# A change to a kernel

A Trainium2 kernel in raw Bass. Each change is traced through the code before it is run; then its result is given, and at the end why.

## The inputs

From the reference program:

~~~python
kernel_name = 'mk_gnn_resnorm_d4_gnn_r16_92e58b'
~~~

The reference program's inputs, by name, type and shape:

~~~text
x: float32 [12500, 64]
src: int32 [400000]
dst: int32 [400000]
edge_type_2: int32 [400000]
edge_weight: float32 [400000]
edge_weight_n2: float32 [400000]
L0_gnn_relation_emb: float32 [2, 64]
L0_gnn_att_w: float32 [128, 1]
L0_gnn_att_b: float32 [1]
L0_gnn_W_w: float32 [64, 64]
L0_gnn_W_b: float32 [64]
L1_gnn_W: float32 [64, 64]
L1_gnn_b: float32 [64]
~~~

## The kernel

This version passes the check below. Parts that the changes do not touch are left out, as marked.

~~~python
import concourse.bass as bass
from concourse import mybir
from concourse.alu_op_type import AluOpType as ALU
from contextlib import ExitStack
F32, I32, I16, BF16 = mybir.dt.float32, mybir.dt.int32, mybir.dt.int16, mybir.dt.bfloat16
ACT = mybir.ActivationFunctionType
AX = mybir.AxisListType
ds = bass.ds
P = 128
N, F, E = 12500, 64, 400000
C = E // P
GC = 5
NG = C // GC
Q = 125
CQ = C // Q
HQ = CQ // GC
GE = GC * P
T = (N + P - 1) // P
NP = T * P
LAST = N - (T - 1) * P
BT_ = 7
NB = T // BT_
BN = BT_ * P
KEYS = 2 * NP
ROWS = KEYS + P
EPS = 1e-5
NTAB = 3
XW = F + 1
CD = 1350
NT = (C - CD) // GC
G0 = CD // GC
D = 5
DT = D * T
WD = 64
WC = 96
FAR = 65536.0
NOWHERE = 1048576.0
R = 6
OHR = 3
BR = 10
PSD = 3
FZ = 4
C0 = 1000
G00 = C0 // GC
NT0 = NG - G00
MSGS = 2
IDXS = 4
UZ = 5
PARTS = [(0, 200, (5,), 4), (200, 300, (3, 2), 4), (300, 500, (2, 2, 1), 4), (500, 700, (1, 1, 1, 1, 1), 3),
         (700, 1050, (1, 1, 1, 1, 1), 4), (1050, CD, (1, 1, 1, 1, 1), D)]
BLOCKS = [(g + sum(parts[:i]), k) for a, b, parts, _ in PARTS for g in range(a, b, GC) for i, k in enumerate(parts)]
NBLK = len(BLOCKS)
BLOCK_OF = [b for b, (_, k) in enumerate(BLOCKS) for _ in range(k)]
def rows_of(c):
    return next((d for _, b, _, d in PARTS if c < b), WD)
ROWS_OF = [rows_of(c) for c, _ in BLOCKS]
NB0 = BLOCK_OF[C0 - 1] + 1
def segments(blocks_n, width):
    first, base = [], None
    for b in range(blocks_n):
        at = N * (BLOCKS[b][0] / C) ** 2
        if base is None or at - base > width - D - 6:
            first.append(b)
            base = at
    return first + [blocks_n], [s for s, (a, z) in enumerate(zip(first, first[1:] + [blocks_n])) for _ in range(a, z)]
SEGS, SEG_OF = segments(NBLK, WC)
NSEG = len(SEGS) - 1
SEGS0, SEG_OF0 = segments(NB0, WD)
NS0 = len(SEGS0) - 1
def slots(seg_of, block_cost, zone_cost, zones_per, slots_n, first):
    blocks_n, segs_n = len(seg_of), seg_of[-1] + 1
    per = (sum(block_cost) + segs_n * zones_per * zone_cost) / (slots_n - 6 - first)
    blocks, zones = [0], [0]
    b = z = 0
    spent = 0.0
    for n in range(slots_n):
        due = per * (n + 1 - first)
        while spent < due and z < segs_n * zones_per and b and z < zones_per * (seg_of[b - 1] + 1) and \
                (b == blocks_n or seg_of[b] != seg_of[b - 1]) and b == blocks[-1]:
            z += 1
            spent += zone_cost
        while spent < due and b < blocks_n and (b == 0 or seg_of[b] == seg_of[b - 1] or
                                                (z == zones_per * seg_of[b] and b == blocks[-1])):
            b += 1
            spent += block_cost[b - 1]
        blocks.append(b)
        zones.append(z)
    assert b == blocks_n and z == segs_n * zones_per
    return blocks, zones
BLOCK_END, ZONE_END = slots(SEG_OF, [max(0.17 * k * d, 0.1 * k * d + 0.16 * d) for (_, k), d in zip(BLOCKS, ROWS_OF)],
                            25.0 / FZ, FZ, NT, 0)
NU = -(-T // 4)
BLOCK0_END, ZONE0_END = slots(SEG_OF0, [0.13 * k * d + 0.24 * d for (_, k), d in zip(BLOCKS[:NB0], ROWS_OF)],
                              11.0, NU // UZ, NT0, 8)
def gathered(l, n):
    per_layer = (NT - n % R + R - 1) // R
    return (l * per_layer + n // R + 1) * 16 * GC
def padded(n):
    return -(-n // 8) * 8
ND, ND0, NTT = padded(NBLK), padded(NB0), padded(NT)
NCB = CD - C0
XB_AT = [min(n for n in range(NT0) if BLOCK0_END[n + 1] > SEGS0[s_]) for s_ in range(NS0)]
def landed(n):
    return [16 * (1 + len(range(k, n, NTAB))) for k in range(NTAB)]
def xw_loads(n):
    return 16 * sum(GC if G00 + m < G0 else 1 for m in range(n % 2, n + 1, 2))
SLICES = [(0, 32), (32, 64), (64, 84), (84, T)]
ZONES = [(0, 25), (25, 50), (50, 74), (74, T)]
def program(nc, x, src, dst, edge_type_2, edge_weight, edge_weight_n2, rel, att_w, att_b, W0, b0, W1, b1, out):
    ctx = ExitStack()
    with ctx:
        def sb(name, shape, dt=F32):
            return ctx.enter_context(nc.sbuf_tensor(name, shape, dt))
        def sem(name):
            return ctx.enter_context(nc.semaphore(name))
        tables = [nc.dram_tensor(f"table{k}", (ROWS, F), F32, kind="Internal").ap() for k in range(NTAB)]
        xt = [nc.dram_tensor(f"xt{l}", (NP, F), F32, kind="Internal").ap() for l in range(3)]
        key_rows = nc.dram_tensor("key_rows", (NG, GE), I16, kind="Internal").ap()
        cmin_d = nc.dram_tensor("cmin_d", (1, C), I32, kind="Internal").ap()
        base_d = nc.dram_tensor("base_d", (1, C), F32, kind="Internal").ap()
        bad_d = nc.dram_tensor("bad_d", (E,), F32, kind="Internal").ap()
        nbad_d = nc.dram_tensor("nbad_d", (1, 4 * NG), I32, kind="Internal").ap()
        nq_d = nc.dram_tensor("nq_d", (1, Q), F32, kind="Internal").ap()
        w_d = nc.dram_tensor("w_d", (2, P, C), F32, kind="Internal").ap()
        src_i = sb("src_i", [P, C], I32)
        dst_l = sb("dst_l", [P, C])
        big = sb("big", [P, 2 * CQ * P + 2 * C])
        y = big[:, 0:2 * CQ * P]
        w1_c, w12_c = (big[:, 2 * CQ * P + k * C:2 * CQ * P + (k + 1) * C] for k in range(2))
        dinfo = sb("dinfo", [1, ND + ND0 + NTT + 32 + 32 + padded(NCB)], I16)
        xs = sb("xs", [P, T * XW])
        acc = sb("acc", [P, NP])
        arena = sb("arena", [P, 11700])
        key_f = arena[:, 0:C]
        same = arena[:, 3125:3765].bitcast(BF16)
        oh = arena[:, 3765:4085].bitcast(BF16)
# ... lines 137 to 149 left out
        GW = GC * XW
        gbuf = arena[:, 0:R * GW]
        OW = GC * WD
# ... lines 153 to 172 left out
        zero_c = sb("zero_c", [P, 1])
# ... lines 174 to 210 left out
        segb0, boff0 = (arena[0:1, rows0 + k * ND0:rows0 + k * ND0 + NB0] for k in range(2))
        gmin = arena[0:1, rows0 + 2 * ND0:rows0 + 2 * ND0 + NT]
        rows1 = rows0 + 2 * ND0 + NTT
        sbase, sbase0 = arena[0:1, rows1:rows1 + NSEG], arena[0:1, rows1 + 32:rows1 + 32 + NS0]
        nq_row = stat[0:1, 0:Q]
        offs_i, offs0_i, cols_i, bases_i, bases0_i, cbase_i = (
            dinfo[:, sum(m[:k]):sum(m[:k + 1])] for m in [(ND, ND0, NTT, 32, 32, padded(NCB))] for k in range(6))
        si = y[:, 0:CD].bitcast(I32)
        badr = r_src
        kd = dst_l[:, 0:CD]
        nslo = src_i[:, 0:CD].bitcast(F32)
        nkt = key_f[:, 0:C0]
        dense = big[:, 0:WC * T]
        w_l = w12_c
        win = big[:, 0:2 * WD * T]
        stage = [big[:, 2 * CQ * P + p * NTAB * BN:2 * CQ * P + (p + 1) * NTAB * BN] for p in range(2)]
        ps = ctx.enter_context(nc.psum_tensor("ps", [P, 4096], F32))
        BK = 512
        ps_bt = ps[0:WD, 0:GE]
        ps_m = ps[:, 2 * BK:2 * BK + GC * F]
        ps_pair = [ps[:, (3 + 2 * p) * BK:(5 + 2 * p) * BK] for p in range(2)]
        ps_tr0 = [ps[:, (3 + p) * BK:(4 + p) * BK] for p in range(2)]
        ps_s = [ps[:, (5 + p) * BK:(6 + p) * BK] for p in range(2)]
        ps_d = [ps[:, k * BK:k * BK + DT] for k in range(PSD)]
        ps_w = [ps[:, (3 + p) * BK:(3 + p) * BK + WD] for p in range(2)]
        ps_f = ps[:, 5 * BK:5 * BK + WC]
        ps_x = ps[:, 6 * BK:6 * BK + P]
        iota_p = ps[:, 7 * BK:7 * BK + DT]
        ps_T = ps[0:F, 0:BN]
        ps_B = [ps[:, (2 + p) * BK:(2 + p) * BK + BT_ * F] for p in range(2)]
# ... lines 241 to 271 left out
        flush_done, cleared, f_add = ([sem(f"{n}{l}") for l in range(3)] for n in ("flush_done", "cleared", "f_add"))
# ... lines 273 to 275 left out
        lo_step = sem("lo_step")
# ... lines 277 to 284 left out
        block = ctx.enter_context(nc.Block())
        def wait_alone(eng, sem_, value):
            eng.wait_ge(sem_, value)
            if not isinstance(value, int):
                eng.sem_inc(passed, 1)
        class Row:
            def __init__(self, eng, nm, row, most):
                self.eng, self.row, self.most = eng, row, most
                self.r = [eng.alloc_register(f"{nm}{k}") for k in range(8)]
            def value(self, i):
                if i % 8 == 0:
                    self.eng.load(self.r, self.row[:, i:i + 8])
                return self.eng.snap(self.r[i % 8], min_val=0, max_val=self.most)
        class Fix:
            def __init__(self, eng, nm):
                self.eng = eng
                self.r = [eng.alloc_register(f"{nm}{k}") for k in range(4)]
                self.n = eng.alloc_register(f"{nm}_n")
            def total(self):
                self.eng.load(self.r, tot_i[0:1, 0:4])
                return self.eng.snap(self.r[0], min_val=0, max_val=E)
            def group(self, g):
                self.eng.load(self.r, badg[:, ds(g * 4, 4)])
                return self.eng.snap(self.r[0], min_val=0, max_val=GE)
            def next(self):
                self.eng.reg_add(self.n, self.n, 1)
                return self.eng.snap(self.n, min_val=1, max_val=3 * C)
        x3 = xs[:, :].rearrange("p (j f) -> p j f", f=XW)
        def bc(ap, n, m):
            return ap.unsqueeze(2).to_broadcast([ap.shape[0], n, m])
        def columns(a):
            return a.rearrange("p (q t) -> p t q", t=CQ)
# ... lines 317 to 319 left out
        def ps_tr(b):
            return ps[:, (b % 4) * BK:(b % 4) * BK + 4 * Q].rearrange("p (t q) -> p t q", q=Q)
        def evacuated(b):
            return [(b + 1) // 2, b // 2]
        def evacuate(eng, copy, which, b0, b1):
            for b in range(b0, b1):
                if b % 2 == which:
                    a, t, n = batches[b]
                    eng.wait_ge(tr_done, b + 1)
                    copy(columns(lists[a][1][:, :])[:, t:t + n, :], ps_tr(b)[:, 0:n, :]).then_inc(ev[which], 1)
# ... lines 330 to 332 left out
            def rows(a):
                return a.rearrange("(q e) -> q e", q=Q)
# ... lines 335 to 547 left out
        def _(act):
# ... lines 549 to 557 left out
            def codes(i):
                if i >= BR // GC:
                    act.wait_ge(blk0_sum, BLOCK_OF[(i - BR // GC) * GC + GC - 1] + 1)
                r = i * GC % BR
                for k in range(GC):
                    ins = act.activation(lo0[:, (r + k) * 2 * P:(r + k + 1) * 2 * P], iota2[:, :], ACT.Abs,
                                         bias=nkt[:, i * GC + k:i * GC + k + 1])
                ins.then_inc(lo0_step, 1)
                act.wait_ge(lo0_step, i + 1)
                at = lo0[:, r * 2 * P:(r + GC) * 2 * P]
                act.activation(at, at, ACT.Relu, bias=1.0, scale=-1.0).then_inc(lo0_done, 1)
            def codes_up_to(i, added):
                while i < C0 // GC and (i < BR // GC or BLOCK_OF[(i - BR // GC) * GC + GC - 1] < added):
                    codes(i)
                    i += 1
                return i
            def turned(u):
                act.wait_ge(at_ps, u + 1)
                if u >= 2:
                    act.wait_ge(s_sum, u - 1)
                w = min(4, T - u % NU * 4) * P
                act.copy(at_sb[u % 2][:, 0:w], ps_tr0[u % 2][:, 0:w]).then_inc(at_done, 1)
            def zone_clear0(z):
                i = z % (NU // UZ) * UZ * 4
                at = win[:, i * P:min(i + UZ * 4, T) * P]
                act.copy(at, zero_c[:, :].to_broadcast([P, at.shape[1]])).then_inc(cleared0, 1)
            code = 0
            for n in range(NT0):
# ... lines 586 to 588 left out
                kw = rows_of((G00 + n) * GC)
                act.copy(bts[0:kw, :], ps_bt[0:kw, :]).then_inc(bts_done, 1)
                for z in range(ZONE0_END[n], ZONE0_END[n + 1]):
                    for u in range(z * UZ, (z + 1) * UZ):
# ... lines 593 to 604 left out
                o = n % MSGS * GC * F
                act.copy(msg[:, o:o + GC * F], ps_m).then_inc(msg_done, 1)
            for t in range(2):
                act.wait_ge(att_z, 1)
                act.activation(att[:, t * T:(t + 1) * T], zatt[:, :], ACT.Sigmoid,
                               bias=relc[:, t:t + 1]).then_inc(att_c, 1)
            for b in range(NB):
                act.wait_ge(zt_ps[0], b + 1)
                act.copy(zT[0], ps_T).then_inc(zt_sb[0], 1)
                act.wait_ge(hb_done, b + 1)
                act.activation(hb, hb, ACT.Tanh).then_inc(th_done, 1)
            def square(k, b):
                act.wait_ge(cen_done, k * NB + b + 1)
                if b >= 2:
                    act.wait_ge(var_done, k * NB + b - 1)
                act.activation(squares[k][b % 2], y[:, b * BT_ * F:(b + 1) * BT_ * F], ACT.Square).then_inc(sq_done, 1)
            def root(k):
                act.wait_ge(var_done, (k + 1) * NB)
                act.activation(stat[:, T:2 * T], stat[:, T:2 * T], ACT.Sqrt, bias=epsc[:, 0:1],
                               scale=1.0 / F).then_inc(sd_done, 1)
            for b in range(NB):
                square(0, b)
            root(0)
            def clear(s_, l):
                for z, (lo, hi) in enumerate(ZONES):
                    act.wait_ge(flush_done[l], s_ * FZ + z + 1)
                    act.copy(dense[:, lo * WC:hi * WC],
                             zero_c[:, :].to_broadcast([P, (hi - lo) * WC])).then_inc(cleared[l], 1)
            steps = 0
            for l in range(3):
                weight = [None, w_l, w_l][l]
                lo_l = los.bitcast(BF16) if l == 0 else los
                if l:
                    act.wait_ge(w_back, l * 16)
                cleared_s = 0
                for i in range(CD // GC):
                    while cleared_s < NSEG - 1 and i > -(-BLOCKS[SEGS[cleared_s + 1]][0] // GC):
                        clear(cleared_s, l)
                        cleared_s += 1
                    if i >= BR // GC:
                        act.wait_ge(blk_sum[l], BLOCK_OF[(i - BR // GC) * GC + GC - 1] + 1)
                    if i >= 1:
                        act.wait_ge(lo_done[l], i)
                    o = (i * GC % BR) * P
                    for k in range(GC):
                        ins = act.activation(lo_d[:, k * P:(k + 1) * P], iota_f[:, 0:P], ACT.Abs,
                                             bias=nslo[:, i * GC + k:i * GC + k + 1])
                    ins.then_inc(lo_step, 1)
                    steps += 1
                    act.wait_ge(lo_step, steps)
                    if weight is None:
                        act.activation(lo_l[:, o:o + GC * P], lo_d, ACT.Relu, bias=1.0,
                                       scale=-1.0).then_inc(lo_done[l], 1)
                        continue
                    act.activation(lo_d, lo_d, ACT.Relu, bias=1.0, scale=-1.0).then_inc(lo_step, 1)
                    steps += 1
                    act.wait_ge(lo_step, steps)
                    for k in range(GC):
                        ins = act.mul(lo_l[:, o + k * P:o + (k + 1) * P], lo_d[:, k * P:(k + 1) * P],
                                      weight[:, i * GC + k:i * GC + k + 1])
                    ins.then_inc(lo_done[l], 1)
                for s_ in range(cleared_s, NSEG):
                    clear(s_, l)
                for b in range(NB + 1):
                    if l == 0 and b < NB:
                        act.wait_ge(zt_ps[1], b + 1)
                        if b:
                            act.wait_ge(b_done[1], b)
                        act.copy(zT[1], ps_T).then_inc(zt_sb[1], 1)
                    if b:
                        square(l + 1, b - 1)
                root(l + 1)
        @block.tensor
        def _(pe):
            pe.wait_ge(const_done, 4)
            for b, (a, t, n) in enumerate(batches):
# ... lines 681 to 686 left out
                for k in range(n):
                    last = pe.transpose(ps_tr(b)[:, k, :], lists[a][0][:, (t + k) * P:(t + k + 1) * P],
                                        ident[0:Q, 0:Q])
                last.then_inc(tr_done, 1)
            pe.wait_ge(ld_c, 7 * 16)
            for k in range(2):
                last = pe.transpose(ps_O[0][0:F, k * F:(k + 1) * F], w_in[:, k * F:(k + 1) * F], ident[0:F, 0:F])
            last.then_inc(wt_ps, 1)
            pe.wait_ge(ev[0], evacuated(len(batches))[0])
            pe.wait_ge(ev[1], evacuated(len(batches))[1])
            pe.wait_ge(wt_done, 2)
            def block_sums0(b):
# ... lines 699 to 707 left out
                for k in range(parts):
                    r = (c + k) % BR
                    for t in range(2):
                        q = (r * 2 + t) * P
                        last = pe.matmul(ps_pair[b % 2][:, t * BK:t * BK + w], lo0[:, q:q + P],
                                         blk0[:, r * DT:r * DT + w], start=(k == 0), stop=(k == parts - 1),
                                         skip_group_check=True)
                last.then_inc(blk0_sum, 1)
            def turn(u):
                s_, i = u // NU, u % NU
                if i == 0:
                    pe.wait_ge(d0_add, SEGS0[s_ + 1])
                if u >= 2:
                    pe.wait_ge(at_done, u - 1)
                for k in range(min(4, T - 4 * i)):
                    last = pe.transpose(ps_tr0[u % 2][:, k * P:(k + 1) * P], win_x[:, 4 * i + k, :], ident[:, :])
                last.then_inc(at_ps, 1)
            def key_sums(u):
                s_, i = u // NU, u % NU
                pe.wait_ge(at_done, u + 1)
                if i == 0:
                    pe.wait_ge(xb_in[s_ % 2], (s_ // 2 + 1) * 32)
                if u >= 2:
                    pe.wait_ge(s_add, u - 1)
                for k in range(min(4, T - 4 * i)):
                    last = pe.matmul(ps_s[u % 2][:, k * P:(k + 1) * P], at_sb[u % 2][:, k * P:(k + 1) * P], xb[s_ % 2],
                                     start=True, stop=True)
                last.then_inc(s_sum, 1)
# ... lines 736 to 763 left out
            with pe.If(fix.total() > 0):
                pe.wait_ge(f0_row, 16)
                pe.reg_mov(fix.n, 0)
                with pe.Fori(0, NG) as g:
                    with pe.If(fix.group(g) > 0):
                        with pe.Fori(0, GC):
                            wait_alone(pe, f0_same, fix.next())
                            pe.matmul(ps_x[:, 0:F], fsame, frow, start=True, stop=True).then_inc(f0_mm, 1)
                    pe.sem_inc(passed, 1)
            pe.sem_inc(passed, 1)
            pe.wait_ge(wt_done, 3)
            def zpath(l, b, wT, to):
                wait_alone(pe, z_done[l], b + 1)
                for k in range(BT_):
                    last = pe.transpose(ps_T[:, k * P:(k + 1) * P], zb[:, k * F:(k + 1) * F], ident[:, :])
                last.then_inc(zt_ps[l], 1)
                pe.wait_ge(zt_sb[l], b + 1)
                for k in range(BT_):
                    last = pe.matmul(to[:, k * F:(k + 1) * F], zT[l][:, k * P:(k + 1) * P], wT,
                                     start=True, stop=True)
                last.then_inc(b_done[l], 1)
            for b in range(NB):
                zpath(0, b, w0T[:, :], ps_B[0])
            pe.reg_mov(fix.n, 0)
            def fixup(l, M):
                with pe.If(fix.total() > 0):
# ... lines 790 to 792 left out
                    with pe.Fori(0, NG) as g:
                        with pe.If(fix.group(g) > 0):
                            with pe.Fori(0, GC):
                                n = fix.next()
                                with pe.Fori(0, T) as j:
                                    wait_alone(pe, fix_one, pe.snap(n * T + j + 1, min_val=1, max_val=3 * C * T + T))
                                    pe.matmul(ps_x[0:M, :], gbuf[:, 0:M], fix_oh, start=True,
                                              stop=True).then_inc(fix_mm, 1)
                        pe.sem_inc(passed, 1)
                pe.sem_inc(passed, 1)
            for l in range(3):
                M = F + 1 if l == 0 else F
                lo_l = los.bitcast(BF16) if l == 0 else los
                blk_l = blk.bitcast(BF16) if l == 0 else blk
                def block_sums(b, l=l, lo_l=lo_l, blk_l=blk_l):
                    c, parts = BLOCKS[b]
                    pe.wait_ge(lo_done[l], c // GC + 1)
                    pe.wait_ge(blk_done[l], b + 1)
                    if b >= PSD:
                        pe.wait_ge(d_add[l], b - PSD + 1)
                    w = ROWS_OF[b] * T
                    for k in range(parts):
                        r = (c + k) % BR
                        last = pe.matmul(ps_d[b % PSD][:, 0:w], lo_l[:, r * P:(r + 1) * P], blk_l[:, r * DT:r * DT + w],
                                         start=(k == 0), stop=(k == parts - 1))
                    last.then_inc(blk_sum[l], 1)
                dv = dense.rearrange("p (s d) -> p s d", s=T)
                def flush_zone(zi, l=l, M=M, dv=dv):
                    s_, z = zi // FZ, zi % FZ
                    if z == 0:
                        pe.wait_ge(d_add[l], SEGS[s_ + 1])
                        if s_:
                            pe.wait_ge(f_add[l], s_)
                    for t in range(*ZONES[z]):
                        last = pe.matmul(ps_f[0:M, :], xs[:, t * XW:t * XW + M], dv[:, t, :], start=(t == 0),
                                         stop=(t == T - 1), skip_group_check=True)
                    last.then_inc(flush_done[l], 1)
                for n in range(NT):
                    for zi in range(ZONE_END[n], ZONE_END[n + 1]):
                        flush_zone(zi)
                    for b in range(BLOCK_END[n], BLOCK_END[n + 1]):
                        block_sums(b)
                    pe.wait_ge(gath[n % R], gathered(l, n))
                    pe.wait_ge(oh_done[l], n + 1)
                    if n >= 2:
                        pe.wait_ge(acc_add[l], n - 1)
                    for k in range(GC):
                        o = (n % R) * GW + k * XW
                        q = (n % OHR) * OW + k * WD
                        last = pe.matmul(ps_w[n % 2][0:M, :], gbuf[:, o:o + M], ohr[:, q:q + WD], start=(k == 0),
                                         stop=(k == GC - 1), skip_group_check=True)
                    last.then_inc(agg_done[l], 1)
                fixup(l, M)
                rhs = w1T[:, :] if l == 0 else ident[0:F, 0:F]
                pe.wait_ge(main_end[l], 1)
                def sums_out(b, l=l, M=M, rhs=rhs):
                    if b >= 2:
                        pe.wait_ge(o_used[l], b - 1)
                    for k in range(BT_):
                        t = b * BT_ + k
                        last = pe.matmul(ps_O[b % 2][:, k * M:(k + 1) * M], acc[0:M, t * P:(t + 1) * P], rhs,
                                         start=True, stop=True)
                    last.then_inc(o_done[l], 1)
                for b in range(NB + 1):
                    if b < NB:
                        sums_out(b)
                    if l == 0 and b:
# ... lines 860 to 863 left out
                        for k in range(BT_):
                            last = pe.transpose(ps_T[:, k * P:(k + 1) * P], own[c % 2][:, k * F:(k + 1) * F],
                                                ident[:, :])
                        last.then_inc(zt_ps[1], 1)
                        pe.wait_ge(zt_sb[1], c + 1)
                        if c >= 2:
                            pe.wait_ge(yl_done, c - 1)
                        for k in range(BT_):
                            last = pe.matmul(ps_B[c % 2][:, k * F:(k + 1) * F], zT[1][:, k * P:(k + 1) * P],
                                             w1T[0:F, 0:F], start=True, stop=True)
                        last.then_inc(b_done[1], 1)
        @block.vector
        def _(dve):
            v = dve
            links = [0]
            def link(ins):
                links[0] += 1
                ins.then_inc(dch, 1)
                v.wait_ge(dch, links[0])
# ... lines 883 to 891 left out
            def per_block(rows, c_view, each):
                b0 = 0
                for c0, c1, parts, _ in PARTS:
                    m = (c1 - c0) // GC
                    r3 = rows[:, b0:b0 + m * len(parts)].rearrange("o (g i) -> o g i", i=len(parts))
                    c3 = c_view[:, c0:c1].rearrange("o (g k) -> o g k", k=GC)
                    for i, k in enumerate(parts):
                        o = sum(parts[:i])
                        each(r3[:, :, i], c3[:, :, o:o + k], m, k)
                    b0 += m * len(parts)
            def least(row, cols, m, k):
                if k == 1:
                    v.tensor_copy(row, cols[:, :, 0])
                else:
                    v.tensor_reduce(row, cols, AX.X, ALU.min)
            def spread_row(row, cols, m, k):
                if k == 1:
                    v.tensor_copy(cols[:, :, 0], row)
                else:
                    v.tensor_copy(cols, bc(row, m, k))
            def spread_bases(row, to, bases, segs):
                for s_ in range(len(segs) - 1):
                    ins = v.tensor_copy(bases[:, s_:s_ + 1], row[:, segs[s_]:segs[s_] + 1])
                link(ins)
                link(v.tensor_scalar(bases, bases, float(N - (WC if segs is SEGS else WD)), None, ALU.min))
                for s_ in range(len(segs) - 1):
                    ins = v.tensor_copy(to[:, segs[s_]:segs[s_ + 1]],
                                        bases[:, s_:s_ + 1].to_broadcast([1, segs[s_ + 1] - segs[s_]]))
                link(ins)
# ... lines 921 to 1000 left out
            def row(ap, m):
                return ap.unsqueeze(1).to_broadcast([P, m, F])
            def dense_codes():
                link(v.tensor_copy(si[:, 0:C0], nkt))
                link(v.tensor_single_scalar(si[:, 0:C0], si[:, 0:C0], 2 * P - 1, ALU.bitwise_and))
                link(v.tensor_single_scalar(nkt, si[:, 0:C0], -1.0, ALU.mult))
                v.sem_inc(codes_done, 1)
            def dense_keys(lo, hi, room):
                rows = rows_of(lo)
                far, tmp = room[:, 0:hi - lo], room[:, hi - lo:2 * (hi - lo)].bitcast(I32)
                at = kd[:, lo:hi]
                link(v.tensor_single_scalar(far, at, 0.0, ALU.is_lt))
                link(v.scalar_tensor_tensor(far, at, float(rows), far, ALU.is_ge, ALU.max))
                link(v.scalar_tensor_tensor(at, far, NOWHERE, at, ALU.mult, ALU.add))
                link(v.tensor_single_scalar(tmp, src_i[:, lo:hi], P.bit_length() - 1, ALU.arith_shift_right))
                link(v.scalar_tensor_tensor(at, tmp, float(rows), at, ALU.mult, ALU.add))
                link(v.tensor_single_scalar(tmp, src_i[:, lo:hi], P - 1, ALU.bitwise_and))
                link(v.tensor_single_scalar(nslo[:, lo:hi], tmp, -1.0, ALU.mult))
            def dense_runs(lo, hi, most):
                cuts = sorted({lo, hi} | {c for _, c, _, _ in PARTS if lo < c < hi})
                return [(c, min(c + most, z)) for a, z in zip(cuts, cuts[1:]) for c in range(a, z, most)]
            def bad_marks():
                link(v.tensor_single_scalar(badr, r_dst, 0.0, ALU.is_lt))
                link(v.scalar_tensor_tensor(badr, r_dst, wlim[:, 0:1], badr, ALU.is_ge, ALU.max))
                v.sem_inc(bad_done, 1)
            def bad_counts():
                link(v.tensor_reduce(nb_q[:, :], badr.rearrange("q (h e) -> q h e", h=HQ), AX.X, ALU.add))
                v.tensor_reduce(nq[:, :], nb_q[:, :], AX.X, ALU.add)
                link(v.tensor_copy(nb_i[:, :].rearrange("q (h w) -> q h w", w=4)[:, :, 0], nb_q[:, :]))
                v.sem_inc(nb_done, 1)
            def bad_total():
                v.wait_ge(nq_l, 16)
                link(v.tensor_reduce(fdst[0:1, :], nq_row, AX.X, ALU.add))
                v.tensor_copy(tot_i[:, :], fdst[0:1, :].to_broadcast([1, 4])).then_inc(tot_done, 1)
            def scores():
                v.wait_ge(ld_c, 7 * 16)
                v.wait_ge(ld_x, 32)
                link(v.tensor_tensor(yv, xv, row(attw[:, 0:F], T), ALU.mult))
                v.tensor_reduce(zatt[:, :], yv, AX.X, ALU.add)
                link(v.tensor_tensor(relb[:, :].rearrange("p (t f) -> p t f", f=F),
                                     relb[:, :].rearrange("p (t f) -> p t f", f=F), row(attw[:, F:2 * F], 2), ALU.mult))
                link(v.tensor_reduce(relc[:, :], relb[:, :].rearrange("p (t f) -> p t f", f=F), AX.X, ALU.add))
                link(v.tensor_scalar(relc[:, :], relc[:, :], attb[:, 0:1], None, ALU.add))
                v.sem_inc(att_z, 1)
            def block_hots0(b):
                c, parts = BLOCKS[b]
                if c + parts > BR:
                    v.wait_ge(blk0_sum, BLOCK_OF[c + parts - 1 - BR] + 1)
                w = ROWS_OF[b] * T
                for k in range(parts):
                    r = (c + k) % BR
                    ins = v.tensor_scalar(blk0[:, r * DT:r * DT + w], iota_p[:, 0:w], kd[:, c + k:c + k + 1], None,
                                          ALU.is_equal)
                ins.then_inc(blk0_done, 1)
            def hots0_up_to(b, added):
                while b < NB0 and (BLOCKS[b][0] + BLOCKS[b][1] <= BR or
                                   BLOCK_OF[BLOCKS[b][0] + BLOCKS[b][1] - 1 - BR] < added):
                    block_hots0(b)
                    b += 1
                return b
            offs0 = Row(v, "dve_z", offs0_i, WD - D)
            win_t = win.rearrange("p (s t d) -> p t s d", s=T, t=2)
            def block_add0(b):
                s_ = SEG_OF0[b]
                if b == SEGS0[s_]:
                    v.wait_ge(cleared0, s_ * (NU // UZ))
                rows = ROWS_OF[b]
                at = win_t[:, :, :, ds(offs0.value(b), rows)]
                if b:
                    v.wait_ge(d0_add, b)
                v.wait_ge(blk0_sum, b + 1)
                new = ps_pair[b % 2].rearrange("p (t c) -> p t c", t=2)[:, :, 0:rows * T]
                v.tensor_tensor(at, at, new.rearrange("p t (s d) -> p t s d", s=T), ALU.add).then_inc(d0_add, 1)
# ... lines 1074 to 1174 left out
            def centre(k, b):
                t = slice(b * BT_, (b + 1) * BT_)
                link(v.tensor_reduce(mean[:, t], yv[:, t, :], AX.X, ALU.add))
                link(v.tensor_scalar(mean[:, t], mean[:, t], 1.0 / F, None, ALU.mult))
                v.tensor_tensor(yv[:, t, :], yv[:, t, :], bc(mean[:, t], BT_, F), ALU.subtract).then_inc(cen_done, 1)
            def spread(k, b):
                v.wait_ge(sq_done, k * NB + b + 1)
                v.tensor_reduce(var[:, b * BT_:(b + 1) * BT_], squares[k][b % 2].rearrange("p (j f) -> p j f", f=F),
                                AX.X, ALU.add).then_inc(var_done, 1)
            def scale(k):
                v.wait_ge(sd_done, k + 1)
                link(v.reciprocal(rstd, var))
                for lo, hi in SLICES:
                    v.tensor_tensor(xv[:, lo:hi, :], yv[:, lo:hi, :], bc(rstd[:, lo:hi], hi - lo, F),
                                    ALU.mult).then_inc(x_new, 1)
# ... lines 1190 to 1192 left out
                if b:
                    spread(0, b - 1)
            scale(0)
            dense_s = dense.rearrange("p (s d) -> p s d", s=T)
            offs = Row(v, "dve_o", offs_i, WC - D)
            cols = Row(v, "dve_c", cols_i, N - WD)
            bases = Row(v, "dve_s", bases_i, N - WC)
            v.reg_mov(fix.n, 0)
            def fixup(l, M, weight):
                with v.If(fix.total() > 0):
                    if l == 0:
# ... lines 1204 to 1233 left out
            for l in range(3):
                M = F + 1 if l == 0 else F
                weight = [None, w_l, w_l][l]
                blk_l = blk.bitcast(BF16) if l == 0 else blk
                v.wait_ge(x_new, (l + 1) * len(SLICES))
                if l == 0:
                    link(v.memset(gbuf.rearrange("p (k f) -> p k f", f=XW)[:, :, F:XW], 1.0))
                    link(v.memset(dense[:, T * F:], 0.0))
                else:
                    v.wait_ge(w_back, l * 16)
                link(v.memset(dense[:, 0:T * F], 0.0))
                def tail_oh(n):
                    q = (n % OHR) * OW
                    return ohr[:, q:q + OW].rearrange("p (k d) -> p k d", k=GC)
                def tail_hots(n, l=l, weight=weight):
                    if n >= OHR:
                        v.wait_ge(agg_done[l], n - OHR + 1)
                    c = CD + n * GC
                    v.tensor_tensor(tail_oh(n), iota_p[:, 0:WD].unsqueeze(1).to_broadcast([P, GC, WD]),
                                    bc(dst_l[:, c:c + GC], GC, WD),
                                    ALU.is_equal).then_inc(oh_done[l] if weight is None else oh_plain[l - 1], 1)
                def tail_weights(n, l=l, weight=weight):
                    if weight is None:
                        return
                    c = CD + n * GC
                    v.wait_ge(oh_plain[l - 1], n + 1)
                    v.tensor_tensor(tail_oh(n), tail_oh(n), bc(weight[:, c:c + GC], GC, WD),
                                    ALU.mult).then_inc(oh_done[l], 1)
                def block_hots(b, l=l, blk_l=blk_l):
                    c, parts = BLOCKS[b]
                    if c + parts > BR:
                        v.wait_ge(blk_sum[l], BLOCK_OF[c + parts - 1 - BR] + 1)
                    w = ROWS_OF[b] * T
                    for k in range(parts):
                        r = (c + k) % BR
                        ins = v.tensor_scalar(blk_l[:, r * DT:r * DT + w], iota_p[:, 0:w], kd[:, c + k:c + k + 1], None,
                                              ALU.is_equal)
                    ins.then_inc(blk_done[l], 1)
                def block_add(b, l=l):
                    s_ = SEG_OF[b]
                    if b == SEGS[s_] and s_:
                        v.wait_ge(cleared[l], s_ * FZ)
                    rows = ROWS_OF[b]
                    at = dense_s[:, :, ds(offs.value(b), rows)]
                    if b:
                        v.wait_ge(d_add[l], b)
                    v.wait_ge(blk_sum[l], b + 1)
                    new = ps_d[b % PSD][:, 0:rows * T].rearrange("p (s d) -> p s d", s=T)
                    v.tensor_tensor(at, at, new, ALU.add).then_inc(d_add[l], 1)
                def flush_add(s_, added, l=l, M=M):
                    at = acc[0:M, ds(bases.value(s_), WC)]
                    v.wait_ge(acc_add[l], added)
                    v.wait_ge(flush_done[l], (s_ + 1) * FZ)
                    v.tensor_tensor(at, at, ps_f[0:M, :], ALU.add).then_inc(f_add[l], 1)
                def tail_add(n, flushed, l=l, M=M):
                    at = acc[0:M, ds(cols.value(n), WD)]
                    if n:
                        v.wait_ge(acc_add[l], n)
                    if flushed:
                        v.wait_ge(f_add[l], flushed)
                    v.wait_ge(agg_done[l], n + 1)
                    v.tensor_tensor(at, at, ps_w[n % 2][0:M, :], ALU.add).then_inc(acc_add[l], 1)
                def hots_up_to(b, added):
                    while b < NBLK and (BLOCKS[b][0] + BLOCKS[b][1] <= BR or
                                        BLOCK_OF[BLOCKS[b][0] + BLOCKS[b][1] - 1 - BR] < added):
                        block_hots(b)
                        b += 1
                    return b
# ... lines 1302 to 1306 left out
                tail_weights(1)
                for n in range(NT):
                    if n:
                        tail_add(n - 1, ZONE_END[n] // FZ)
                    if n + 2 < NT:
                        tail_hots(n + 2)
                    hot = hots_up_to(hot, BLOCK_END[n])
                    if n + 2 < NT:
                        tail_weights(n + 2)
                    for s_ in range(ZONE_END[n] // FZ, ZONE_END[n + 1] // FZ):
                        flush_add(s_, n)
                    for b in range(BLOCK_END[n], BLOCK_END[n + 1]):
                        block_add(b)
                        hot = hots_up_to(hot, b + 1)
                tail_add(NT - 1, NSEG)
                v.wait_ge(acc_add[l], NT)
                v.sem_inc(fix_free, 1)
                fixup(l, M, weight)
                v.wait_ge(cleared[l], NSEG * FZ)
                v.drain()
                v.sem_inc(main_end[l], 1)
                def batch(a, b):
                    return a[:, b * BT_:(b + 1) * BT_, :]
# ... lines 1330 to 1357 left out
_INS = ["x", "src", "dst", "edge_type_2", "edge_weight", "edge_weight_n2", "L0_gnn_relation_emb", "L0_gnn_att_w",
        "L0_gnn_att_b", "L0_gnn_W_w", "L0_gnn_W_b", "L1_gnn_W", "L1_gnn_b"]
def kernel(**inputs):
# ... lines 1361 to 1366 left out
    for name in _INS:
        a = _np.ascontiguousarray(inputs[name])
        arrays[f"in_{name}_dram"] = a
        args.append(nc.dram_tensor(f"in_{name}_dram", a.shape, _mybir.dt.from_np(a.dtype), kind="ExternalInput").ap())
    args.append(nc.dram_tensor("out_0_dram", (N, F), F32, kind="ExternalOutput").ap())
# ... lines 1372 to 1375 left out
~~~

## The check

Each version is built for the chip and then run in the instruction-level simulator with its race detector on. The run must end, and the outputs must be finite and agree with the reference within bounds. A version can fail by a data race, a semaphore race, a deadlock, NaN or inf, wrong values, a read of memory that it has not written, or a refusal by the build. The simulator fills memory that was never written with NaN and refuses most reads of bytes that still belong to an earlier tile. The race detector takes semaphore waits and drains, with what follows from them, as order. Queue order serves between TensorE's matmuls and transposes, except in the row-tile case below; on another engine it does not order a compute instruction's write after an earlier compute instruction's read, whatever the distance. It also counts as data races, when nothing orders them, two engines on one PSUM bank and 32-partition quadrant, reads included; two matmuls from different row tiles of one tiling mode into one bank and quadrant; and two Pool instructions in which different Q7 cores both read or both write the same 16 partitions, the cores being counted from each operand's start partition. A wait on an engine's compute instruction covers its earlier compute instructions. Most reads of SBUF or PSUM bytes last written under another tensor's name are refused, padding included.

## Change 1, to the kernel above

~~~diff
--- before.py
+++ after.py
@@ -32,14 +32,14 @@
 D = 5
 DT = D * T
 WD = 64
-WC = 96
+WC = 58
 FAR = 65536.0
 NOWHERE = 1048576.0
 R = 6
 OHR = 3
 BR = 10
-PSD = 3
-FZ = 4
+PSD = 4
+FZ = 7
 C0 = 1000
 G00 = C0 // GC
 NT0 = NG - G00
@@ -55,17 +55,17 @@
     return next((d for _, b, _, d in PARTS if c < b), WD)
 ROWS_OF = [rows_of(c) for c, _ in BLOCKS]
 NB0 = BLOCK_OF[C0 - 1] + 1
-def segments(blocks_n, width):
+def segments(blocks_n, width, slack):
     first, base = [], None
     for b in range(blocks_n):
         at = N * (BLOCKS[b][0] / C) ** 2
-        if base is None or at - base > width - D - 6:
+        if base is None or at - base > width - D - slack:
             first.append(b)
             base = at
     return first + [blocks_n], [s for s, (a, z) in enumerate(zip(first, first[1:] + [blocks_n])) for _ in range(a, z)]
-SEGS, SEG_OF = segments(NBLK, WC)
+SEGS, SEG_OF = segments(NBLK, WC, 4)
 NSEG = len(SEGS) - 1
-SEGS0, SEG_OF0 = segments(NB0, WD)
+SEGS0, SEG_OF0 = segments(NB0, WD, 6)
 NS0 = len(SEGS0) - 1
 def slots(seg_of, block_cost, zone_cost, zones_per, slots_n, first):
     blocks_n, segs_n = len(seg_of), seg_of[-1] + 1
@@ -87,8 +87,33 @@
         zones.append(z)
     assert b == blocks_n and z == segs_n * zones_per
     return blocks, zones
-BLOCK_END, ZONE_END = slots(SEG_OF, [max(0.17 * k * d, 0.1 * k * d + 0.16 * d) for (_, k), d in zip(BLOCKS, ROWS_OF)],
-                            25.0 / FZ, FZ, NT, 0)
+def trailing_slots(block_cost, zone_cost):
+    work = []
+    for s_ in range(NSEG + 1):
+        blocks = list(range(SEGS[s_], SEGS[s_ + 1])) if s_ < NSEG else []
+        zones = [(max(len(blocks) // 5, 2) + z * len(blocks) * 3 // (5 * FZ), z) for z in range(FZ if s_ else 0)]
+        for i, b in enumerate(blocks):
+            work += [(zone_cost, False) for at, _ in zones if at == i] + [(block_cost[b], True)]
+        work += [(zone_cost, False) for at, _ in zones if at >= len(blocks)]
+    per = sum(cost for cost, _ in work) / (NT - 6)
+    blocks, zones = [0], [0]
+    i, spent = 0, 0.0
+    for n in range(NT):
+        b, z = blocks[-1], zones[-1]
+        while i < len(work) and spent < per * (n + 1):
+            cost, is_block = work[i]
+            if not is_block and z % FZ == 0 and zones[-1] < z:
+                break
+            spent, i, b, z = spent + cost, i + 1, b + is_block, z + (not is_block)
+        blocks.append(b)
+        zones.append(z)
+    assert blocks[-1] == NBLK and zones[-1] == NSEG * FZ
+    for s_ in range(2, NSEG):
+        freed = next(n for n in range(NT) if zones[n + 1] >= (s_ - 1) * FZ)
+        assert freed < next(n for n in range(NT) if blocks[n + 1] > SEGS[s_])
+    return blocks, zones
+BLOCK_END, ZONE_END = trailing_slots(
+    [max(0.17 * k * d, 0.12 * k * d + 0.14 * d + 0.2) for (_, k), d in zip(BLOCKS, ROWS_OF)], 1.7)
 NU = -(-T // 4)
 BLOCK0_END, ZONE0_END = slots(SEG_OF0, [0.13 * k * d + 0.24 * d for (_, k), d in zip(BLOCKS[:NB0], ROWS_OF)],
                               11.0, NU // UZ, NT0, 8)
@@ -105,7 +130,7 @@
 def xw_loads(n):
     return 16 * sum(GC if G00 + m < G0 else 1 for m in range(n % 2, n + 1, 2))
 SLICES = [(0, 32), (32, 64), (64, 84), (84, T)]
-ZONES = [(0, 25), (25, 50), (50, 74), (74, T)]
+ZONES = [(z * T // FZ, (z + 1) * T // FZ) for z in range(FZ)]
 def program(nc, x, src, dst, edge_type_2, edge_weight, edge_weight_n2, rel, att_w, att_b, W0, b0, W1, b1, out):
     ctx = ExitStack()
     with ctx:
@@ -124,13 +149,15 @@
         w_d = nc.dram_tensor("w_d", (2, P, C), F32, kind="Internal").ap()
         src_i = sb("src_i", [P, C], I32)
         dst_l = sb("dst_l", [P, C])
-        big = sb("big", [P, 2 * CQ * P + 2 * C])
+        AR = 11700
+        mem = sb("mem", [P, AR + 2 * CQ * P + 2 * C])
+        big = mem[:, AR:]
         y = big[:, 0:2 * CQ * P]
         w1_c, w12_c = (big[:, 2 * CQ * P + k * C:2 * CQ * P + (k + 1) * C] for k in range(2))
-        dinfo = sb("dinfo", [1, ND + ND0 + NTT + 32 + 32 + padded(NCB)], I16)
+        dinfo = sb("dinfo", [1, ND + ND0 + NTT + 64 + 32 + padded(NCB)], I16)
         xs = sb("xs", [P, T * XW])
         acc = sb("acc", [P, NP])
-        arena = sb("arena", [P, 11700])
+        arena = mem[:, 0:AR]
         key_f = arena[:, 0:C]
         same = arena[:, 3125:3765].bitcast(BF16)
         oh = arena[:, 3765:4085].bitcast(BF16)
@@ -211,16 +238,18 @@
         segb0, boff0 = (arena[0:1, rows0 + k * ND0:rows0 + k * ND0 + NB0] for k in range(2))
         gmin = arena[0:1, rows0 + 2 * ND0:rows0 + 2 * ND0 + NT]
         rows1 = rows0 + 2 * ND0 + NTT
-        sbase, sbase0 = arena[0:1, rows1:rows1 + NSEG], arena[0:1, rows1 + 32:rows1 + 32 + NS0]
+        sbase, sbase0 = arena[0:1, rows1:rows1 + NSEG], arena[0:1, rows1 + 64:rows1 + 64 + NS0]
         nq_row = stat[0:1, 0:Q]
         offs_i, offs0_i, cols_i, bases_i, bases0_i, cbase_i = (
-            dinfo[:, sum(m[:k]):sum(m[:k + 1])] for m in [(ND, ND0, NTT, 32, 32, padded(NCB))] for k in range(6))
+            dinfo[:, sum(m[:k]):sum(m[:k + 1])] for m in [(ND, ND0, NTT, 64, 32, padded(NCB))] for k in range(6))
         si = y[:, 0:CD].bitcast(I32)
         badr = r_src
         kd = dst_l[:, 0:CD]
         nslo = src_i[:, 0:CD].bitcast(F32)
         nkt = key_f[:, 0:C0]
-        dense = big[:, 0:WC * T]
+        DENSE_AT = 9730
+        dense = [mem[:, DENSE_AT + p * WC * T:DENSE_AT + (p + 1) * WC * T] for p in range(2)]
+        assert DENSE_AT + 2 * WC * T <= AR + 2 * CQ * P + C
         w_l = w12_c
         win = big[:, 0:2 * WD * T]
         stage = [big[:, 2 * CQ * P + p * NTAB * BN:2 * CQ * P + (p + 1) * NTAB * BN] for p in range(2)]
@@ -231,10 +260,10 @@
         ps_pair = [ps[:, (3 + 2 * p) * BK:(5 + 2 * p) * BK] for p in range(2)]
         ps_tr0 = [ps[:, (3 + p) * BK:(4 + p) * BK] for p in range(2)]
         ps_s = [ps[:, (5 + p) * BK:(6 + p) * BK] for p in range(2)]
-        ps_d = [ps[:, k * BK:k * BK + DT] for k in range(PSD)]
+        ps_d = [ps[:, k * BK:k * BK + DT] for k in (0, 1, 2, 6)]
         ps_w = [ps[:, (3 + p) * BK:(3 + p) * BK + WD] for p in range(2)]
         ps_f = ps[:, 5 * BK:5 * BK + WC]
-        ps_x = ps[:, 6 * BK:6 * BK + P]
+        ps_x = ps[:, 5 * BK + 2 * P:5 * BK + 3 * P]
         iota_p = ps[:, 7 * BK:7 * BK + DT]
         ps_T = ps[0:F, 0:BN]
         ps_B = [ps[:, (2 + p) * BK:(2 + p) * BK + BT_ * F] for p in range(2)]
@@ -625,46 +654,48 @@
             for b in range(NB):
                 square(0, b)
             root(0)
-            def clear(s_, l):
-                for z, (lo, hi) in enumerate(ZONES):
-                    act.wait_ge(flush_done[l], s_ * FZ + z + 1)
-                    act.copy(dense[:, lo * WC:hi * WC],
-                             zero_c[:, :].to_broadcast([P, (hi - lo) * WC])).then_inc(cleared[l], 1)
-            steps = 0
+            def clear(zi, l):
+                lo, hi = ZONES[zi % FZ]
+                act.wait_ge(flush_done[l], zi + 1)
+                act.copy(dense[zi // FZ % 2][:, lo * WC:hi * WC],
+                         zero_c[:, :].to_broadcast([P, (hi - lo) * WC])).then_inc(cleared[l], 1)
             for l in range(3):
                 weight = [None, w_l, w_l][l]
                 lo_l = los.bitcast(BF16) if l == 0 else los
                 if l:
                     act.wait_ge(w_back, l * 16)
-                cleared_s = 0
-                for i in range(CD // GC):
-                    while cleared_s < NSEG - 1 and i > -(-BLOCKS[SEGS[cleared_s + 1]][0] // GC):
-                        clear(cleared_s, l)
-                        cleared_s += 1
+                def codes(i, l=l, weight=weight, lo_l=lo_l):
                     if i >= BR // GC:
                         act.wait_ge(blk_sum[l], BLOCK_OF[(i - BR // GC) * GC + GC - 1] + 1)
                     if i >= 1:
                         act.wait_ge(lo_done[l], i)
                     o = (i * GC % BR) * P
+                    at = CD // GC * (l if l < 2 else 1) + (2 * i if l else i)
+                    if l == 2:
+                        at += 2 * CD // GC
                     for k in range(GC):
                         ins = act.activation(lo_d[:, k * P:(k + 1) * P], iota_f[:, 0:P], ACT.Abs,
                                              bias=nslo[:, i * GC + k:i * GC + k + 1])
                     ins.then_inc(lo_step, 1)
-                    steps += 1
-                    act.wait_ge(lo_step, steps)
+                    act.wait_ge(lo_step, at + 1)
                     if weight is None:
                         act.activation(lo_l[:, o:o + GC * P], lo_d, ACT.Relu, bias=1.0,
                                        scale=-1.0).then_inc(lo_done[l], 1)
-                        continue
+                        return
                     act.activation(lo_d, lo_d, ACT.Relu, bias=1.0, scale=-1.0).then_inc(lo_step, 1)
-                    steps += 1
-                    act.wait_ge(lo_step, steps)
+                    act.wait_ge(lo_step, at + 2)
                     for k in range(GC):
                         ins = act.mul(lo_l[:, o + k * P:o + (k + 1) * P], lo_d[:, k * P:(k + 1) * P],
                                       weight[:, i * GC + k:i * GC + k + 1])
                     ins.then_inc(lo_done[l], 1)
-                for s_ in range(cleared_s, NSEG):
-                    clear(s_, l)
+                i = 0
+                for n in range(NT + 1):
+                    while i < CD // GC and (i < BR // GC or BLOCK_OF[(i - BR // GC) * GC + GC - 1] < BLOCK_END[n] or
+                                            n < NT and BLOCK_OF[i * GC] < BLOCK_END[n + 1]):
+                        codes(i)
+                        i += 1
+                    for zi in range(ZONE_END[n - 1] if n else 0, ZONE_END[n]):
+                        clear(zi, l)
                 for b in range(NB + 1):
                     if l == 0 and b < NB:
                         act.wait_ge(zt_ps[1], b + 1)
@@ -816,22 +847,22 @@
                         last = pe.matmul(ps_d[b % PSD][:, 0:w], lo_l[:, r * P:(r + 1) * P], blk_l[:, r * DT:r * DT + w],
                                          start=(k == 0), stop=(k == parts - 1))
                     last.then_inc(blk_sum[l], 1)
-                dv = dense.rearrange("p (s d) -> p s d", s=T)
-                def flush_zone(zi, l=l, M=M, dv=dv):
+                def flush_zone(zi, l=l, M=M):
                     s_, z = zi // FZ, zi % FZ
                     if z == 0:
                         pe.wait_ge(d_add[l], SEGS[s_ + 1])
                         if s_:
                             pe.wait_ge(f_add[l], s_)
                     for t in range(*ZONES[z]):
-                        last = pe.matmul(ps_f[0:M, :], xs[:, t * XW:t * XW + M], dv[:, t, :], start=(t == 0),
+                        last = pe.matmul(ps_f[0:M, :], xs[:, t * XW:t * XW + M],
+                                         dense[s_ % 2][:, t * WC:(t + 1) * WC], start=(t == 0),
                                          stop=(t == T - 1), skip_group_check=True)
                     last.then_inc(flush_done[l], 1)
                 for n in range(NT):
+                    for b in range(BLOCK_END[n], BLOCK_END[n + 1]):
+                        block_sums(b)
                     for zi in range(ZONE_END[n], ZONE_END[n + 1]):
                         flush_zone(zi)
-                    for b in range(BLOCK_END[n], BLOCK_END[n + 1]):
-                        block_sums(b)
                     pe.wait_ge(gath[n % R], gathered(l, n))
                     pe.wait_ge(oh_done[l], n + 1)
                     if n >= 2:
@@ -1193,7 +1224,7 @@
                 if b:
                     spread(0, b - 1)
             scale(0)
-            dense_s = dense.rearrange("p (s d) -> p s d", s=T)
+            dense_s = [d.rearrange("p (s d) -> p s d", s=T) for d in dense]
             offs = Row(v, "dve_o", offs_i, WC - D)
             cols = Row(v, "dve_c", cols_i, N - WD)
             bases = Row(v, "dve_s", bases_i, N - WC)
@@ -1238,10 +1269,11 @@
                 v.wait_ge(x_new, (l + 1) * len(SLICES))
                 if l == 0:
                     link(v.memset(gbuf.rearrange("p (k f) -> p k f", f=XW)[:, :, F:XW], 1.0))
-                    link(v.memset(dense[:, T * F:], 0.0))
+                    link(v.memset(mem[:, DENSE_AT:AR], 0.0))
+                    link(v.memset(mem[:, AR + T * F:DENSE_AT + 2 * WC * T], 0.0))
                 else:
                     v.wait_ge(w_back, l * 16)
-                link(v.memset(dense[:, 0:T * F], 0.0))
+                link(v.memset(y[:, 0:T * F], 0.0))
                 def tail_oh(n):
                     q = (n % OHR) * OW
                     return ohr[:, q:q + OW].rearrange("p (k d) -> p k d", k=GC)
@@ -1271,10 +1303,10 @@
                     ins.then_inc(blk_done[l], 1)
                 def block_add(b, l=l):
                     s_ = SEG_OF[b]
-                    if b == SEGS[s_] and s_:
-                        v.wait_ge(cleared[l], s_ * FZ)
+                    if b == SEGS[s_] and s_ >= 2:
+                        v.wait_ge(cleared[l], (s_ - 1) * FZ)
                     rows = ROWS_OF[b]
-                    at = dense_s[:, :, ds(offs.value(b), rows)]
+                    at = dense_s[s_ % 2][:, :, ds(offs.value(b), rows)]
                     if b:
                         v.wait_ge(d_add[l], b)
                     v.wait_ge(blk_sum[l], b + 1)
@@ -1307,17 +1339,20 @@
                 tail_weights(1)
                 for n in range(NT):
                     if n:
-                        tail_add(n - 1, ZONE_END[n] // FZ)
+                        tail_add(n - 1, ZONE_END[n - 1] // FZ)
                     if n + 2 < NT:
                         tail_hots(n + 2)
                     hot = hots_up_to(hot, BLOCK_END[n])
                     if n + 2 < NT:
                         tail_weights(n + 2)
-                    for s_ in range(ZONE_END[n] // FZ, ZONE_END[n + 1] // FZ):
-                        flush_add(s_, n)
+                    if n:
+                        for s_ in range(ZONE_END[n - 1] // FZ, ZONE_END[n] // FZ):
+                            flush_add(s_, n)
                     for b in range(BLOCK_END[n], BLOCK_END[n + 1]):
                         block_add(b)
                         hot = hots_up_to(hot, b + 1)
+                for s_ in range(ZONE_END[NT - 1] // FZ, NSEG):
+                    flush_add(s_, NT - 1)
                 tail_add(NT - 1, NSEG)
                 v.wait_ge(acc_add[l], NT)
                 v.sem_inc(fix_free, 1)
~~~

### Trace

1. The diff in order.
- `WC` 96→58, `PSD` 3→4, `FZ` 4→7; `segments` gains `slack` (4 for `SEGS`, 6 for `SEGS0`).
- `slots(...)` for the layers gives way to `trailing_slots`; `ZONES` becomes 7 even zones.
- `big` and `arena` become slices of one tensor `mem`; `dinfo` and the `sbase` rows widen from 32 to 64.
- `dense` becomes two buffers at `DENSE_AT = 9730`.
- PSUM: `ps_d` takes banks 0, 1, 2, 6; `ps_x` moves to bank 5, columns 256..384.
- ACT: `clear` works per zone, `codes` is paced by slots, and `lo_step` waits are computed.
- PE: blocks before zones in a slot; a flush reads `dense[s_ % 2]`.
- DVE: memset ranges, the `cleared` wait, `flush_add` one slot later, and a final flush loop.

2. Memory. `big` has 6400+6250 = 12650 columns, so `mem` has 24350, the same sum as before. One dense buffer is 58*98 = 5684 columns: `dense[0]` is 9730..15414 and `dense[1]` is 15414..21098. The assert bound is 11700+6400+3125 = 21225, so it holds. `w_l = w12_c` starts at 21225 and is untouched. In `big` coordinates the end is 9398, below the old 9408, so only arena columns 9730..11700 are newly used. `dinfo` grows by 64 bytes.

3. Who else uses arena 9730..11700 during a layer? `gbuf` is 1950 columns. If `ohr` (960), `los` (1280), `blk` (4900) and `lo_d` (640) follow it, the sum is exactly 9730. Their definitions, and those of `squares`, `own`, `zb` and `hb`, are left out. The constant matches the sum, but the tail buffers cannot be confirmed. This stays the main unknown.

4. Initial zeros. At l=0 the memsets cover 9730..11700, then 11700+6272 = 17972..21098, then `y[:, 0:T*F]` = 11700..17972. Together these are the whole of both buffers, each under `link`. At l=1 and l=2 only the `y` part is set again; the rest must be zero from clears. The `clear` calls run for every zone up to `ZONE_END[NT]`, and DVE waits `cleared[l], NSEG * FZ` before `main_end`, so that holds.

5. `lo_step`. `CD // GC` = 270. l=0: `at = i`, waits 1..270. l=1: `at = 270 + 2i`, waits up to 810. l=2: 270+540+2i, so the first wait is 811. This equals the running count. `codes` shadows the phase-0 function only after `codes_up_to` has had its last call, so no early call changes.

6. Slot sizes. Block costs are 3.4 (5 chunks), 2.2 and 1.72 (3 and 2), 1.24 (1 chunk, 4 rows), 0.98 (3 rows), 1.5 (5 rows). Block total is about 1482. Positions run to 12500*(1350/3125)^2 = 2333, with a cut past 49, so NSEG is about 46, and zones cost about 547. `per` is about 2029/349 = 5.8. A slot then holds at most 6 blocks. NSEG is below 64, so the widened rows hold.

7. Do the schedule asserts hold? A late segment of 15 blocks has zones at 3,4,5,6,8,9,10; five blocks (7.5) follow before the next segment. A shared slot would need under about 5.8-1.7 = 4.1, so the last zone of s-2 is in an earlier slot than `SEGS[s]`. With 20 blocks, 6*1.24 = 7.4 follow. The `break` can bite only near the end, where six slots are spare. Both asserts hold by this estimate.

8. PE and DVE at slot n. PE zone 0 of s waits `d_add >= SEGS[s_ + 1]`; those block adds are in DVE slots up to n, which need `agg_done` n, zones of slots below n, and the block sums that PE issues before the zones of slot n. It also waits `f_add >= s_`. The `break` puts zone 0 of s at least one slot after the last zone of s-1, and DVE issues `flush_add(s_-1, n)` there before its block adds. `tail_add(n - 1, ZONE_END[n - 1] // FZ)` asks for exactly the flushes issued through slot n-1. `flush_add(s_, n)` waits `acc_add >= n`, issued just before. No cycle here.

9. ACT at slot n issues codes and then the clears of slot n-1. Could codes wait on a block that itself waits for those clears? A code forced by `BLOCK_OF[i * GC] < BLOCK_END[n + 1]` waits for the last block of group i-2. For single chunks that is the start block minus 6, at most BLOCK_END[n+1]-7. With at most 6 blocks per slot it lies before slot n. For groups (2,2,1) it is minus 4 with slots of at most 4; for (3,2), minus 3 with at most 3; for 5-chunk blocks, minus 2 with at most 2. So the wait falls on earlier slots, and the clear follows. `SEGS[s]` in slot n needs clears of slots up to n-1, which ACT issues at index n. No deadlock.

10. Last trips. At n = NT the code condition is true for every remaining i, with `n < NT` guarding `BLOCK_END[n + 1]`. The final loop flushes any segment completed in slot NT-1 with `acc_add >= NT-1`, already issued. `tail_add(NT - 1, NSEG)` then waits for all flushes. Two neighbouring flushes are ordered by PE's `f_add` wait and DVE's `flush_done` wait.

11. Races on dense. Segment s adds into parity s%2 while PE reads the other. The first block with s>=2 waits `cleared >= (s_ - 1) * FZ`, covering segments through s-2. Each clear waits `flush_done >= zi + 1`, after PE's read, which itself followed the `d_add` wait. Later blocks chain through `d_add`. Segments 0 and 1 follow the linked memsets, so each access has an order.

12. PSUM. Block b waits `d_add >= b-3` for b>=4 and reuses bank b%4 of the four. Banks 0, 1, 2, 6 are disjoint from `ps_w` (3, 4), `ps_f` (5), `iota_p` (7). At layer entry b=3 writes bank 6 with no `d_add` wait, but `blk_done >= 4` covers earlier DVE reads. `ps_x` in bank 5 has `start=True`, which per the Trainium skill's PSUM page clears bits of the whole bank; in a layer's `fixup` it runs only after that layer's flushes are complete and read (`f_add >= NSEG` precedes `fix_free`). `fixup` is partly left out. `ps_f` zones accumulate across slots with nothing else started in bank 5 in between, `start` at t=0 and `stop` at t=97.

13. Window width. Estimated offsets are at most 49 and `offs` allows 53. Local noise over 1900 edges is about 1.2 rows, so 4 rows of slack suffice typically; edges outside go to the `NOWHERE` marks and the fixup path. Offset plus 5 rows is at most 58.

14. Weighing. Every printed wait closes. The riskiest new access is the dense buffer in arena 9730..11700: the l=0 memset and the `NSEG * FZ` wait close it in the printed lines, while unseen tail buffers there could leave nonzero data. No failure follows from the printed code, so the forecast is a pass.

Verdict before the run: it passes the check (chance of passing: 77 in 100).

### Result

The version passed the check. It also gave the right result on a Trainium2 chip.

## Why change 1 passed

A near version failed with a data race:

~~~text
PsumBankConflict: PSUM bank conflict (core 0): DVE READ(ps) and the earlier PE WRITE(ps) both use PSUM bank 5, partitions 0-31, and nothing orders them: the earlier instruction is PE instruction #18900 and engine DVE is only synchronized with PE instructions through #18884.
Prior Instruction I-83313 :  PE Matmult out=[dt.float32@ps_set+2560:[[4096, 65], [1, 58]]] in=[dt.float32@mem_set+11412:[[24350, 128], [1, 58]], dt.float32@xs_set+1885:[[6370, 128], [1, 65]]] start_tensor_calc=False stop_tensor_calc=False tile_size=(128, 128) tile_position=(0, 0) 
[cut]
~~~

From that version to this one:

~~~diff
--- before.py
+++ after.py
@@ -103,4 +103,6 @@
         while i < len(work) and spent < per * (n + 1):
             cost, is_block = work[i]
+            if not is_block and z % FZ == 0 and zones[-1] < z:
+                break
             spent, i, b, z = spent + cost, i + 1, b + is_block, z + (not is_block)
         blocks.append(b)
@@ -261,5 +263,5 @@
         ps_d = [ps[:, k * BK:k * BK + DT] for k in (0, 1, 2, 6)]
         ps_w = [ps[:, (3 + p) * BK:(3 + p) * BK + WD] for p in range(2)]
-        ps_f = [ps[:, 5 * BK + p * WD:5 * BK + p * WD + WC] for p in range(2)]
+        ps_f = ps[:, 5 * BK:5 * BK + WC]
         ps_x = ps[:, 5 * BK + 2 * P:5 * BK + 3 * P]
         iota_p = ps[:, 7 * BK:7 * BK + DT]
@@ -850,8 +852,8 @@
                     if z == 0:
                         pe.wait_ge(d_add[l], SEGS[s_ + 1])
-                        if s_ >= 2:
-                            pe.wait_ge(f_add[l], s_ - 1)
+                        if s_:
+                            pe.wait_ge(f_add[l], s_)
                     for t in range(*ZONES[z]):
-                        last = pe.matmul(ps_f[s_ % 2][0:M, :], xs[:, t * XW:t * XW + M],
+                        last = pe.matmul(ps_f[0:M, :], xs[:, t * XW:t * XW + M],
                                          dense[s_ % 2][:, t * WC:(t + 1) * WC], start=(t == 0),
                                          stop=(t == T - 1), skip_group_check=True)
@@ -1315,5 +1317,5 @@
                     v.wait_ge(acc_add[l], added)
                     v.wait_ge(flush_done[l], (s_ + 1) * FZ)
-                    v.tensor_tensor(at, at, ps_f[s_ % 2][0:M, :], ALU.add).then_inc(f_add[l], 1)
+                    v.tensor_tensor(at, at, ps_f[0:M, :], ALU.add).then_inc(f_add[l], 1)
                 def tail_add(n, flushed, l=l, M=M):
                     at = acc[0:M, ds(cols.value(n), WD)]
~~~

The easiest place to break is bank 5, where PE writes flush sums and DVE reads them. The current code has one `ps_f`. PE's zone 0 runs `if s_: pe.wait_ge(f_add[l], s_)`, so no matmul of segment s starts before DVE has read segment s-1. DVE's `flush_done[l], (s_ + 1) * FZ` covers the other direction.

The near version kept two halves, `5 * BK + p * WD`, in the same bank and waited only `f_add[l], s_ - 1` from segment 2 on. Segment s could then be written while DVE read segment s-1. The message shows this: `ps_set+2560` is 5*512, half 0; `mem_set+11412` is 9730+29*58 and `xs_set+1885` is 29*65, so it is t=29 of an even segment, in zone 2. The DVE read is likely `flush_add` on the odd half. Disjoint columns do not help: the checker's rule and the Trainium skill's PSUM page both go by bank and 32-partition quadrant.

The stricter wait needs the added `break`. DVE issues `flush_add` one slot after the last zone. Zone 0 of the next segment, placed in the last zone's own slot, would wait for it, while DVE's preceding `tail_add` waits for that slot's `agg_done`: a deadlock by the code, not run.

The trace in hindsight. The forecast was right. Step 8 (the `break`, `f_add >= s_`) and step 10 ("Two neighbouring flushes are ordered") decided it.

Step 9 does not prove "for (3,2), minus 3 with at most 3": 1.72+2.2+1.72 = 5.64 is below `per` (about 5.85, as `segments` gives 47 segments), so by the costs alone four blocks could fit in a slot. The awaited block could then be the first of slot n. It would be harmless: its sum waits for `d_add` b-3, in an earlier slot, whose clears were already issued.

Step 3 rested on left-out definitions, step 12 partly on left-out `fixup`, and step 13 on a guessed noise figure. For the tested inputs the pass settles the doubt about arena columns 9730..11700.

To carry over. When an accumulator shared by PE and DVE is split or its waits are loosened, count the PSUM bank and quadrant, not the columns. When the wait is tightened instead, check that the static schedule issues the awaited read before the other engine needs the waiting one.
